# A change to a kernel

A Trainium2 kernel in raw Bass. Each change is traced through the code before it is run; then its result is given, and at the end why.

## The inputs

From the reference program:

~~~python
kernel_name = 'mk_hybrid_d2_jaxref_r8_1fa5bc'
~~~

The reference program's inputs, by name, type and shape:

~~~text
L0_attn_a_x: float32 [32, 256, 128]
L0_attn_a_ln_gamma: float32 [128]
L0_attn_a_ln_beta: float32 [128]
L0_attn_a_in_w_f: float32 [512, 128]
L0_attn_a_conv_w_f: float32 [256, 1, 4]
L0_attn_a_conv_b_f: float32 [256]
L0_attn_a_xp_w_f: float32 [40, 256]
L0_attn_a_dtp_w_f: float32 [256, 8]
L0_attn_a_dtp_b_f: float32 [256]
L0_attn_a_A_log_f: float32 [256, 16]
L0_attn_a_D_f: float32 [256]
L0_attn_a_out_w_f: float32 [128, 256]
L0_attn_a_in_w_b: float32 [512, 128]
L0_attn_a_conv_w_b: float32 [256, 1, 4]
L0_attn_a_conv_b_b: float32 [256]
L0_attn_a_xp_w_b: float32 [40, 256]
L0_attn_a_dtp_w_b: float32 [256, 8]
L0_attn_a_dtp_b_b: float32 [256]
L0_attn_a_A_log_b: float32 [256, 16]
L0_attn_a_D_b: float32 [256]
L0_attn_a_out_w_b: float32 [128, 256]
L0_attn_a_proj_w: float32 [128, 256]
L0_attn_a_proj_b: float32 [128]
L0_attn_b_A: float32 [128, 128]
L0_attn_b_B: float32 [128, 128]
L0_attn_b_C: float32 [128, 128]
L0_attn_b_gamma: float32 [128]
L0_attn_b_beta: float32 [128]
L0_ffn_dw_kernel: float32 [128, 1, 3]
L0_ffn_dw_bias: float32 [128]
L0_ffn_pw_w: float32 [128, 128]
L0_ffn_pw_b: float32 [128]
L0_ffn_router_w: float32 [8, 128]
L0_ffn_router_b: float32 [8]
L0_ffn_expert_w: float32 [8, 128, 128]
L0_ffn_expert_b: float32 [8, 128]
L0_ffn_out_w: float32 [128, 128]
L0_ffn_out_b: float32 [128]
L0_ffn_norm_w: float32 [128]
L0_ffn_ff_down_w: float32 [32, 128]
L0_ffn_ff_down_b: float32 [32]
L0_ffn_ff_up_w: float32 [128, 32]
L0_ffn_ff_up_b: float32 [128]
L1_attn_a_qkv_w: float32 [128, 384]
L1_attn_a_qkv_b: float32 [384]
L1_attn_a_rq_w: float32 [128, 32]
L1_attn_a_rq_b: float32 [32]
L1_attn_a_rkv_w: float32 [128, 64]
L1_attn_a_rkv_b: float32 [64]
L1_attn_a_rout_w: float32 [32, 128]
L1_attn_a_rout_b: float32 [128]
L1_attn_a_out_w: float32 [128, 128]
L1_attn_a_out_b: float32 [128]
L1_attn_a_gl_w: float32 [8, 1]
L1_attn_a_gr_w: float32 [8, 1]
L1_attn_b_Wq: float32 [128, 128]
L1_attn_b_Wk: float32 [128, 128]
L1_attn_b_Wv: float32 [128, 128]
L1_attn_b_Wo: float32 [128, 128]
L1_ffn_ln_gamma: float32 [128]
L1_ffn_ln_beta: float32 [128]
L1_ffn_router_w: float32 [128, 8]
L1_ffn_gate_up_w: float32 [8, 128, 1024]
L1_ffn_down_w: float32 [8, 512, 128]
L1_ffn_shared_gate_up_w: float32 [128, 256]
L1_ffn_shared_down_w: float32 [128, 128]
~~~

## The kernel

This version passes the check below. Parts that the changes do not touch are left out, as marked.

~~~python
from contextlib import ExitStack, contextmanager
import numpy as np
import concourse.bass as bass
from concourse import mybir
F32 = mybir.dt.float32
F32R = mybir.dt.float32r
BF16 = mybir.dt.bfloat16
ALU = mybir.AluOpType
ACT = mybir.ActivationFunctionType
AX_X = mybir.AxisListType.X
D = 128
NSEQ, S = 32, 256
TOK = NSEQ * S
T = 512
SEQ_T = T // S
NT = TOK // T
LEAD = 64
NST = 16
RANK = 8
NE = 8
# ... lines 21 to 39 left out
def layer_norm(nc, stage, mem, src, dst, affine=None, twice=False, residual=None, route=None):
    with ExitStack() as ctx:
# ... lines 42 to 44 left out
        ps_mean = [mem.bank[0], mem.bank[1]]
        ps_var = [mem.bank[2], mem.bank[3]]
        rstd1 = [mem.bank[4], mem.bank[5]]
        rstd = [mem.bank[6], mem.bank[7]]
        (mean_ready, centered, squared, var_ready, log_done, rstd_ready, added, scaled, shifted, logits_ready, logits_read) = ctx.enter_context(
            signals(nc, stage, "mean", "centered", "squared", "var", "log", "rstd", "added", "scaled", "shifted", "logits", "logits_read"))
# ... lines 51 to 61 left out
        def _(pe):
# ... lines 63 to 69 left out
            def logits(t):
# ... lines 71 to 189 left out
def mamba(nc, mem, X, U):
    w = mem.w
    UNITS = 2 * NT
    CHUNK, SLOTS = 2, 4
# ... lines 194 to 199 left out
    with ExitStack() as ctx:
        def sb(name, shape, dt=F32):
            return ctx.enter_context(nc.sbuf_tensor("mamba_" + name, [D, *shape], dt))
# ... lines 203 to 210 left out
        first = sb("first", [T], BF16)
        second = sb("second", [T], BF16)
        parts = sb("parts", [2, T], BF16)
# ... lines 214 to 248 left out
        def _(sp):
# ... lines 250 to 253 left out
            for q in range(UNITS):
# ... lines 255 to 260 left out
                for c in range(CHUNKS):
                    chunk = q * CHUNKS + c
                    sp.wait_ge(bu_ready, CHUNK * (chunk - SLOTS + 1) + LEAD)
                    rows = b_rows[q % 2, c * CHUNK:(c + 1) * CHUNK, :].rearrange("n t -> (n t)")
# ... lines 265 to 269 left out
        def _(pool):
# ... lines 271 to 300 left out
            def drive(q, n):
                J = NST * q + n
# ... lines 303 to 314 left out
            def weigh(J):
                pool.wait_ge(scanned, 2 * J + 2 + LEAD)
                pool.sem_inc(PASSED[0], 1)
                q, n = J // NST, J % NST
                pool.wait_ge(c_landed[q % 2], 16 * (q // 2 + 1) + LEAD)
                pool.sem_inc(PASSED[0], 1)
                c = c_rows[:, q % 2, POOLED_C.index(n), :].unsqueeze(1).to_broadcast([D, 2, T])
                nc.gpsimd.tensor_tensor(bu[:, J % BU, :, :], bu[:, J % BU, :, :], c, ALU.mult).then_inc(weighed_pool, 1)
# ... lines 323 to 325 left out
            for q in range(UNITS):
                more = q + 1 < UNITS
                for n in range(NST):
                    J = NST * q + n
# ... lines 330 to 342 left out
        def _(pe):
# ... lines 344 to 346 left out
            def convolve(q, h, half):
# ... lines 348 to 352 left out
                to = by_seq(work[position["conv", q, h] % 2])
# ... lines 354 to 358 left out
            def project_gate(q, h):
                d = q % 2
                to = by_seq(claim(("gate", q, h)))
                nc.tensor.matmul(to, w["in_" + DIRS[d]][:, 256 + h * 128:256 + (h + 1) * 128], xpad[:, d, :, PAD:PAD + S],
                                 start=True, stop=True).then_inc(work_ready, 1)
            def project_u(q):
                d = q % 2
                to = claim(("xdbl", q, 0))
# ... lines 367 to 371 left out
            def project_dt(q, h):
                to = claim(("dt", q, h))
# ... lines 374 to 400 left out
            def out(q):
                to = claim(("out", q, 0))
# ... lines 403 to 547 left out
        def _(dve):
# ... lines 549 to 557 left out
            def weigh(J):
                dve.wait_ge(c_ready, vector_until[J + 1] + LEAD)
                dve.wait_ge(scanned, 2 * J + 2 + LEAD)
                nc.vector.tensor_tensor(bu[:, J % BU, :, :], bu[:, J % BU, :, :], c_bc.unsqueeze(1).to_broadcast([D, 2, T]), ALU.mult).then_inc(weighed_vector, 1)
# ... lines 562 to 566 left out
            for q in range(UNITS):
                for n in range(NST):
                    J = NST * q + n
# ... lines 570 to 576 left out
SUB = T // 128
NB = TOK // 128
def over_experts(one):
    return one.unsqueeze(2).to_broadcast([128, NB, NE])
class Choice:
    def __init__(self, nc, ctx, stage, mem, logits):
        def sb(name, *shape):
            return ctx.enter_context(nc.sbuf_tensor(stage + "_" + name, [128, *shape], F32))
        self.nc, self.logits = nc, logits
        self.rev = mem.const["rev"].unsqueeze(1).to_broadcast([128, NB, NE])
        self.hits, self.rest = sb("hits", NB, NE), sb("rest", NB, NE)
        self.first, self.second = sb("first", NB, NE), sb("second", NB, NE)
        self.max1, self.max2, self.at1, self.at2 = sb("max1", NB), sb("max2", NB), sb("at1", NB), sb("at2", NB)
        self.power, self.total, self.w1, self.w2 = sb("power", NB), sb("total", NB), sb("w1", NB), sb("w2", NB)
        (self.step, self.gap_ready, self.power_ready) = ctx.enter_context(signals(nc, stage, "step", "gap", "power"))
    def pick(self, dve, n, of, top, at, hit):
        nc, step = self.nc, self.step
        nc.vector.tensor_reduce(top[:, :], of, AX_X, ALU.max).then_inc(step, 1)
        dve.wait_ge(step, n + 1 + LEAD)
        nc.vector.tensor_tensor(self.hits[:, :, :], of, over_experts(top[:, :]), ALU.is_equal).then_inc(step, 1)
        dve.wait_ge(step, n + 2 + LEAD)
        nc.vector.tensor_tensor(self.hits[:, :, :], self.hits[:, :, :], self.rev, ALU.mult).then_inc(step, 1)
        dve.wait_ge(step, n + 3 + LEAD)
        nc.vector.tensor_reduce(at[:, :], self.hits[:, :, :], AX_X, ALU.max).then_inc(step, 1)
        dve.wait_ge(step, n + 4 + LEAD)
        nc.vector.tensor_tensor(hit[:, :, :], self.rev, over_experts(at[:, :]), ALU.is_equal).then_inc(step, 1)
        dve.wait_ge(step, n + 5 + LEAD)
    def vector(self, dve):
        nc, step = self.nc, self.step
# ... lines 606 to 623 left out
        (weighed, done) = ctx.enter_context(signals(nc, stage + "_comb", "weighed", "done"))
# ... lines 625 to 655 left out
        def sb(name, *shape):
            return ctx.enter_context(nc.sbuf_tensor(stage + "_" + name, [D, *shape], F32))
# ... lines 658 to 660 left out
        (zeroed, padded, conv_ready, c_ready, x1_ready, stored, logits_ready, logits_read) = ctx.enter_context(signals(
            nc, stage, "zeroed", "padded", "conv", "c", "x1", "stored", "logits", "logits_read"))
# ... lines 663 to 734 left out
def split_comb(nc, dve, comb, rest, parts, split):
# ... lines 736 to 739 left out
    nc.vector.tensor_copy(parts[:, :, NE:2 * NE], rest).then_inc(split, 1)
    dve.wait_ge(split, 3 + LEAD)
    nc.vector.tensor_tensor(parts[:, :, 2 * NE:3 * NE], rest, parts[:, :, NE:2 * NE], ALU.subtract).then_inc(split, 1)
# ... lines 743 to 748 left out
def l0_experts(nc, stage, mem, U, comb):
    w = mem.w
    PAIRS = NE // 2
    with ExitStack() as ctx:
        def sb(name, *shape, dt=F32):
# ... lines 754 to 768 stand in the diff
        @block.gpsimd
        def _(pool):
# ... lines 771 to 777 stand in the diff
                nc.gpsimd.tensor_tensor(x[:, s, 1, :], U[:, cols(t)], x[:, s, 0, :], ALU.subtract).then_inc(x_ready, 1)
            def tile(t, s, last):
                for p in range(PAIRS):
                    pool.wait_ge(weighed_ready, NE * t + 2 * p + 2 + LEAD)
                    pool.sem_inc(PASSED[0], 1)
                    nc.gpsimd.tensor_tensor(weighed[:, 2 * p, :], weighed[:, 2 * p, :], weighed[:, 2 * p + 1, :], ALU.add).then_inc(paired, 1)
                    if p == 0 and not last:
# ... lines 785 to 790 stand in the diff
            tiles_with_next(pool, tile)
        @block.tensor
        def _(pe):
            def turn(t, s):
                pe.wait_ge(parts_copied, t + 1 + LEAD)
# ... lines 796 to 802 stand in the diff
                    pe.wait_ge(x_ready, t + 1 + LEAD)
                pe.wait_ge(ye_ready, NE * t + e - 1 + LEAD)
                high, low = mem.expert_high[:, e * D:(e + 1) * D], mem.expert_low[:, e * D:(e + 1) * D]
                nc.tensor.matmul(mem.bank[e % 2], high, x[:, s, 0, :], start=True, stop=False)
                nc.tensor.matmul(mem.bank[e % 2], high, x[:, s, 1, :], start=False, stop=False)
                nc.tensor.matmul(mem.bank[e % 2], low, x[:, s, 0, :], start=False, stop=True).then_inc(expert_ready, 1)
            def spread(t, s, e):
# ... lines 810 to 816 stand in the diff
                pe.wait_ge(out_read, t - 1 + LEAD)
                nc.tensor.matmul(mem.bank[4 + s], w["out"], total[:, s, :], start=True, stop=True).then_inc(out_ready, 1)
            def tile(t, s, last):
                for e in range(NE):
                    expert(t, s, e)
                    spread(t, s, e)
# ... lines 823 to 829 left out
        @block.scalar
        def _(act):
# ... lines 832 to 838 stand in the diff
                nc.scalar.activation(x[:, s, 0, :], U[:, cols(t)], ACT.Identity).then_inc(x_high, 1)
            def tile(t, s, last):
                for e in range(NE):
                    act.wait_ge(expert_ready, NE * t + e + 1 + LEAD)
                    act.wait_ge(weighed_ready, NE * t + e - 1 + LEAD)
                    nc.scalar.activation(ye[:, e % 2, :], mem.bank[e % 2], ACT.Silu, bias=w["expert_b"][:, e:e + 1]).then_inc(ye_ready, 1)
# ... lines 845 to 852 left out
        def _(dve):
            def weigh(t, e):
                dve.wait_ge(ye_ready, NE * t + e + 1 + LEAD)
                dve.wait_ge(spread_ready, NE * t + e + 1 + LEAD)
                nc.vector.tensor_tensor(weighed[:, e, :], ye[:, e % 2, :], mem.bank[2 + e % 2], ALU.mult).then_inc(weighed_ready, 1)
# ... lines 858 to 885 left out
def rms_norm(nc, stage, mem, U, weight):
    with ExitStack() as ctx:
        def sb(name, *shape):
            return ctx.enter_context(nc.sbuf_tensor(stage + "_" + name, [D, *shape], F32))
        sq, logv = sb("sq", 2, T), sb("logv", 2, T)
        rstd = [mem.bank[2], mem.bank[3]]
# ... lines 892 to 965 left out
def l0_ffn(nc, stage, mem, X, U):
    with ExitStack() as ctx:
        logits = ctx.enter_context(nc.sbuf_tensor(stage + "_logits", [128, NB, NE], F32))
# ... lines 969 to 976 left out
def rnn(nc, mem, U, H, split):
    w = mem.w
    with ExitStack() as ctx:
# ... lines 980 to 994 left out
        def _(pe):
# ... lines 996 to 998 left out
            def chunk(c, par, more):
                for k in range(STEPS):
# ... lines 1001 to 1003 left out
                    first = isinstance(c, int) and c == 0 and k == 0
# ... lines 1005 to 1040 left out
def project_add(nc, stage, mem, weight, src, dst, bias=None):
# ... lines 1042 to 1068 left out
def recurrent(nc, mem, X, U, split):
    layer_norm(nc, "rnn_ln", mem, X, U)
    with nc.sbuf_tensor("H", [D, TOK], F32) as H:
# ... lines 1072 to 1079 left out
NBLK = 2 * TOK // BLK + NE - 1
ROW = D + 4
QUART = BLK // 128
GU = 2 * F
# ... lines 1084 to 1106 left out
class SplitExperts:
    SLOTS = 3
    def __init__(self, nc, ctx, mem, dram, where):
        self.nc, self.mem, self.dram, self.where = nc, mem, dram, where
        mem.moe, mem.moe_where = dram, where
        mem.shared = ctx.enter_context(nc.sbuf_tensor("shared_parts", [D, 2, 2, 128], F32R))
        mem.shared_down = ctx.enter_context(nc.sbuf_tensor("shared_down", [D, D], F32))
    def allocate(self, ctx):
        nc = self.nc
        self.whole = ctx.enter_context(nc.sbuf_tensor("split_whole", [D, self.SLOTS, GU], F32))
        self.parts = ctx.enter_context(nc.sbuf_tensor("split_parts", [D, self.SLOTS, 2, GU], F32R))
# ... lines 1118 to 1158 left out
            nc.gpsimd.tensor_tensor(self.parts_of(i, 1), self.whole[:, i % SLOTS, 0:self.columns(i)[1]], self.parts_of(i, 0), ALU.subtract).then_inc(self.done, 1)
class Routing:
    pass
# ... lines 1162 to 1168 stand in the diff
    w = mem.w
    PICKED, PLACED = 11, 20
    with ExitStack() as ctx:
        def sb(name, *shape):
            return ctx.enter_context(nc.sbuf_tensor(stage + "_" + name, [128, *shape], F32))
        sq, logv = sb("sq", 2, T), sb("logv", 2, T)
        hits, rest = sb("hits", GB, NE), sb("rest", GB, NE)
        first, second = sb("first", GB, NE), sb("second", GB, NE)
        max1, max2, at2 = sb("max1", GB), sb("max2", GB), sb("at2", GB)
        power, total = sb("power", GB), sb("total", GB)
        chosen, restart, place, running = sb("chosen", NE, GB), sb("restart", NE, GB), sb("place", NE, GB), sb("running", NE, GB)
        slots, seen, base = sb("slots", 2, GB), sb("seen", NE), sb("base", NE)
        past = sb("past", NE, CHUNKS_OF)
# ... lines 1182 to 1188 stand in the diff
             "small_read", "made", "slots", "meta", "rows_turned", "rows_taken", "summed", "planned"))
        block = ctx.enter_context(nc.Block())
        by_token = lambda ap: ap.rearrange("p e j -> p j e")
# ... lines 1192 to 1197 stand in the diff
            return (t - 4) // GT if t >= 4 and t % GT == 0 and (t - 4) // GT < NG else None
        @block.gpsimd
        def _(pool):
            nc.gpsimd.memset(restart[:, :, :], 1.0).then_inc(made, 1)
            nc.gpsimd.memset(ones[:, :], 1.0).then_inc(made, 1)
            nc.gpsimd.memset(seen[:, :], 0.0).then_inc(made, 1)
# ... lines 1204 to 1206 left out
            nc.gpsimd.tensor_copy(plan.sent[:, :, D + 3], w["rows"]).then_inc(made, 1)
            pool.wait_ge(made, 5 + LEAD)
            pool.sem_inc(PASSED[0], 1)
            for t in range(FRONT):
                pool.wait_ge(rows_taken, t + 1 + LEAD)
                pool.sem_inc(PASSED[0], 1)
                pool.wait_ge(slots_ready, t // GT + 1 + LEAD)
                pool.sem_inc(PASSED[0], 1)
                pool.wait_ge(meta_ready, t // GT + 1 + LEAD)
                pool.sem_inc(PASSED[0], 1)
                plan.scatter(t)
        @block.tensor
        def _(pe):
            def mean(t):
                pe.wait_ge(centered, t - 1 + LEAD)
                nc.tensor.matmul(ps_mean[t % 2], mem.avg, src[:, cols(t)], start=True, stop=True).then_inc(mean_ready, 1)
            def var(t):
                pe.wait_ge(squared, t + 1 + LEAD)
                pe.wait_ge(log_done, t - 1 + LEAD)
# ... lines 1226 to 1265 stand in the diff
                act.wait_ge(centered, t + 1 + LEAD)
                act.wait_ge(var_ready, t - 1 + LEAD)
                nc.scalar.activation(sq[:, t % 2, :], dst[:, cols(t)], ACT.Square).then_inc(squared, 1)
            def rsqrt(t):
                act.wait_ge(var_ready, t + 1 + LEAD)
                nc.scalar.activation(logv[:, t % 2, :], ps_var[t % 2], ACT.Ln, bias=mem.eps2, scale=1.0 + EPS).then_inc(log_done, 1)
                act.wait_ge(log_done, t + 1 + LEAD)
                act.wait_ge(scaled, t + LEAD)
# ... lines 1274 to 1280 stand in the diff
                nc.scalar.activation(power[:, :], power[:, :], ACT.Exp).then_inc(power_ready, 1)
            nc.scalar.preload_act_table_set(LN_AND_EXP)
            square(0)
            for t in range(NT + 3):
                if t + 1 < NT:
# ... lines 1286 to 1295 stand in the diff
                dve.wait_ge(mean_ready, t + 1 + LEAD)
                nc.vector.tensor_tensor(dst[:, cols(t)], src[:, cols(t)], ps_mean[t % 2], ALU.subtract).then_inc(centered, 1)
            def scale(t):
                dve.wait_ge(rstd_ready, t + 1 + LEAD)
                dve.wait_ge(squared, t + 1 + LEAD)
                nc.vector.scalar_tensor_tensor(dst[:, cols(t)], dst[:, cols(t)], affine[0], rstd, ALU.mult, ALU.mult).then_inc(scaled, 1)
                dve.wait_ge(scaled, t + 1 + LEAD)
                nc.vector.tensor_scalar(dst[:, cols(t)], dst[:, cols(t)], affine[1], None, ALU.add).then_inc(shifted, 1)
            def pick(n, of, top, at, hit):
                nc.vector.tensor_reduce(top, of, AX_X, ALU.max).then_inc(step, 1)
                dve.wait_ge(step, n + 1 + LEAD)
                nc.vector.tensor_tensor(hits[:, :, :], of, over_e(top), ALU.is_equal).then_inc(step, 1)
                dve.wait_ge(step, n + 2 + LEAD)
                nc.vector.tensor_tensor(hits[:, :, :], hits[:, :, :], rev, ALU.mult).then_inc(step, 1)
                dve.wait_ge(step, n + 3 + LEAD)
                nc.vector.tensor_reduce(at, hits[:, :, :], AX_X, ALU.max).then_inc(step, 1)
# ... lines 1312 to 1323 stand in the diff
                nc.vector.tensor_tensor(power[:, :], max2[:, :], max1[:, :], ALU.subtract).then_inc(gap_ready, 1)
                nc.vector.tensor_tensor(by_token(chosen[:, :, :]), first[:, :, :], second[:, :, :], ALU.add).then_inc(step, 1)
                dve.wait_ge(made, 5 + LEAD)
                dve.wait_ge(step, n + 12 + LEAD)
# ... lines 1328 to 1335 stand in the diff
                nc.vector.tensor_tensor(place[:, :, :], place[:, :, :], base[:, :].unsqueeze(2).to_broadcast([128, NE, GB]), ALU.add).then_inc(step, 1)
                dve.wait_ge(step, n + 16 + LEAD)
                nc.vector.tensor_tensor(first[:, :, :], first[:, :, :], by_token(place[:, :, :]), ALU.mult).then_inc(step, 1)
                nc.vector.tensor_tensor(second[:, :, :], second[:, :, :], by_token(place[:, :, :]), ALU.mult).then_inc(step, 1)
                dve.wait_ge(step, n + 17 + LEAD)
                nc.vector.tensor_reduce(slots[:, 0, :], first[:, :, :], AX_X, ALU.add).then_inc(step, 1)
                dve.wait_ge(step, n + 18 + LEAD)
                nc.vector.tensor_reduce(slots[:, 1, :], second[:, :, :], AX_X, ALU.add).then_inc(step, 1)
                dve.wait_ge(step, n + PLACED + LEAD)
                nc.vector.tensor_copy(plan.slots[:, :, subs], slots[:, :, :]).then_inc(slots_ready, 1)
            def weight(g):
                subs = slice(g * GB, (g + 1) * GB)
                dve.wait_ge(power_ready, g + 1 + LEAD)
                nc.vector.tensor_scalar(total[:, :], power[:, :], 1.0, None, ALU.add).then_inc(planned, 1)
                dve.wait_ge(planned, 2 * g + 1 + LEAD)
                nc.vector.reciprocal(plan.sent[:, subs, D], total[:, :]).then_inc(planned, 1)
                dve.wait_ge(planned, 2 * g + 2 + LEAD)
                nc.vector.tensor_tensor(plan.sent[:, subs, D + 1], power[:, :], plan.sent[:, subs, D], ALU.mult).then_inc(meta_ready, 1)
            def plan_blocks():
                n = 2 * NG
# ... lines 1356 to 1362 stand in the diff
                dve.wait_ge(planned, n + 2 + LEAD)
                nc.vector.tensor_reduce(needed[:, :], past[:, :, :], AX_X, ALU.add).then_inc(planned, 1)
                dve.wait_ge(planned, n + 3 + LEAD)
                nc.vector.tensor_tensor_scan(ends[:, :], ones[:, :], needed[:, :], 0.0, ALU.mult, ALU.add).then_inc(planned, 1)
                dve.wait_ge(planned, n + 4 + LEAD)
                nc.vector.tensor_tensor(starts[:, :], ends[:, :], needed[:, :], ALU.subtract).then_inc(planned, 1)
                nc.vector.tensor_tensor(open_[:, :, :], over_blocks(ends[:, :]), ordinals, ALU.is_le).then_inc(planned, 1)
                dve.wait_ge(planned, n + 6 + LEAD)
                nc.vector.tensor_tensor(begun[:, :, :], over_blocks(starts[:, :]), ordinals, ALU.is_le).then_inc(planned, 1)
                nc.vector.tensor_reduce(expert[:, :], open_[:, :, :], AX_X, ALU.add).then_inc(planned, 1)
                dve.wait_ge(planned, n + 8 + LEAD)
                nc.vector.tensor_tensor(begun[:, :, :], begun[:, :, :], open_[:, :, :], ALU.subtract).then_inc(planned, 1)
                nc.vector.tensor_scalar(expert[:, :], expert[:, :], float(NE - 1), None, ALU.min).then_inc(planned, 1)
                dve.wait_ge(planned, n + 10 + LEAD)
                nc.vector.tensor_tensor(open_[:, :, :], begun[:, :, :], over_blocks(starts[:, :]), ALU.mult).then_inc(planned, 1)
                nc.vector.tensor_tensor(begun[:, :, :], begun[:, :, :], over_blocks(counts[:, :]), ALU.mult).then_inc(planned, 1)
                dve.wait_ge(planned, n + 12 + LEAD)
                nc.vector.tensor_reduce(begin[:, :], open_[:, :, :], AX_X, ALU.add).then_inc(planned, 1)
                nc.vector.tensor_reduce(held[:, :], begun[:, :, :], AX_X, ALU.add).then_inc(planned, 1)
                dve.wait_ge(planned, n + 14 + LEAD)
                nc.vector.tensor_tensor(chunk[:, :], w["blocks"], begin[:, :], ALU.subtract).then_inc(planned, 1)
                dve.wait_ge(planned, n + 15 + LEAD)
                nc.vector.scalar_tensor_tensor(plan.limit[:, :], chunk[:, :], -float(BLK), held[:, :], ALU.mult, ALU.add)
                nc.vector.tensor_scalar(chunk[:, :], chunk[:, :], float(CHUNKS_OF - 1), None, ALU.min).then_inc(planned, 1)
                dve.wait_ge(planned, n + 16 + LEAD)
                nc.vector.scalar_tensor_tensor(plan.block[:, :], expert[:, :], float(CHUNKS_OF), chunk[:, :], ALU.mult, ALU.add)
                nc.vector.tensor_copy(plan.expert[:, :], expert[:, :])
                nc.vector.tensor_scalar(plan.mark[:, :], expert[:, :], -1.0, float(NE), ALU.mult, ALU.add)
# ... lines 1391 to 1404 stand in the diff
    G = len(chunks)
    results, parts_dram = mem.scratch["results"], mem.scratch["gate_up"]
    blocks_of_pairs = mem.scratch["pairs"].rearrange("(n r) c -> n r c", r=BLK)
    with ExitStack() as ctx:
        def sb(name, *shape, dt=F32):
            return ctx.enter_context(nc.sbuf_tensor(stage + "_" + name, [D, *shape], dt))
# ... lines 1411 to 1690 left out
def l1_ffn(nc, stage, mem, X, U, out=None):
    with ExitStack() as ctx:
        plan = Routing()
        plan.sent = ctx.enter_context(nc.sbuf_tensor(stage + "_sent", [128, NB, ROW], F32))
        plan.slots = ctx.enter_context(nc.sbuf_tensor(stage + "_slots", [128, 2, NB], mybir.dt.uint32))
        plan.mark = ctx.enter_context(nc.sbuf_tensor(stage + "_mark", [128, NBLK], F32))
        plan.limit = ctx.enter_context(nc.sbuf_tensor(stage + "_limit", [128, NBLK], F32))
        plan.expert = ctx.enter_context(nc.sbuf_tensor(stage + "_expert", [128, NBLK], mybir.dt.int32))
        plan.block = ctx.enter_context(nc.sbuf_tensor(stage + "_block", [128, NBLK], mybir.dt.int32))
        plan.scattered = ctx.enter_context(from_zero(nc, stage + "_scattered", *"0123"))
# ... lines 1701 to 1705 left out
        plan.scatter = scatter
        l1_front(nc, stage + "_front", mem, X, U, (mem.w["l1_gamma"], mem.w["l1_beta"]), plan)
        l1_experts(nc, stage + "_moe", mem, X, U, plan, out)
HEADS, HD = 16, 8
LHEADS, LD = 4, 32
LAT = 64
POOLED = S // LAT
QB = 2
SCALE = float(HD) ** -0.5
class GateMix:
    def __init__(self, mem):
        self.mem = mem
    def allocate(self, nc, ctx, stage):
        def sb(name, *shape):
            return ctx.enter_context(nc.sbuf_tensor(stage + "_" + name, [128, *shape], F32))
        self.nc = nc
        self.lat = sb("lat_tile", 2, T)
        self.both = sb("both", QB, 2, D)
# ... lines 1724 to 1733 left out
        tile, at = s // 4, s % 4 * 128
# ... lines 1735 to 1744 left out
        nc, both = self.nc, self.both[:, s % QB, :, :]
# ... lines 1746 to 1763 left out
    def finish(self, dve, s, heads_ready):
        nc, z, both = self.nc, self.z[:, s % QB, :], self.both[:, s % QB, :, :]
# ... lines 1766 to 1768 left out
        nc.vector.tensor_tensor(by_head, by_head, z.unsqueeze(2).to_broadcast([128, HEADS, HD]), ALU.mult).then_inc(self.scaled, 1)
        dve.wait_ge(self.scaled, s + 1 + LEAD)
        nc.vector.tensor_tensor(both[:, 0, :], both[:, 0, :], both[:, 1, :], ALU.add).then_inc(heads_ready, 1)
G, GH = 4, 4
# ... lines 1773 to 1775 left out
STEPS_A = NSEQ * QB
T_LAG, O_LAG = 2, 3
def stacked_attention(nc, stage, mem, U, rope, masks, seeds, valid=None, mix=None):
    w = mem.w
    dram = mem.scratch["qk"]
# ... lines 1781 to 1787 stand in the diff
        whole = sb("whole", 2, T) if rope else None
        v = sb("v", VR, SUB, HEADS * (HD + 1) + WIDE - HD - 1)
        q_st = sb("q_st", 2, G, T, dt=F32R)
# ... lines 1791 to 1795 left out
        powers = sb("powers", PT, GH * 128)
        sums = sb("sums", 2, G * 128)
        inverse = sb("inverse", 2, G, GH)
        (work_ready, work_read, hi_ready, lo_ready, turned_ready, whole_ready, v_stored, cleared, bd_cleared, st_cleared, kst_cleared, rows_stored, s_ready, s_read, q_max_ready, q_bd_ready,
         t_ready, seeded, powers_ready, weighed, sums_ready, tok_ready, inverted, masked, heads_ready) = ctx.enter_context(signals(
# ... lines 1801 to 1809 left out
        S_BANK, T_BANK, O_BANK = (0, 1), (2, 3), (4, 6)
# ... lines 1811 to 1870 left out
        def _(sp):
# ... lines 1872 to 1875 left out
            def spread(name, to, tile, landed):
                for i in range(GH):
                    for part in range(PARTS):
                        rows = dram[tile % 2, source(name, part), 32 * i:32 * i + 32, :].rearrange("(g j) t -> j g t", g=G)
# ... lines 1880 to 1889 left out
            def spread_diagonal(b):
                if b >= 2:
                    sp.wait_ge(s_read, s_number(2 * (b - 2) + 1, 7) + 1 + LEAD)
                for i in range(GH):
                    for part in range(PARTS):
                        rows = dram[b // 2 % 2, source("k", part), 32 * i:32 * i + 32, b % 2 * S:b % 2 * S + S].rearrange("(g j) t -> j g t", g=G)
# ... lines 1896 to 1971 left out
        def _(pe):
# ... lines 1973 to 1997 left out
            def scores(s, k):
# ... lines 1999 to 2007 left out
                to = mem.bank[S_BANK[number % 2]].rearrange("p (h k) -> p h k", h=n)
# ... lines 2009 to 2018 left out
            def scores_turned(s, k):
# ... lines 2020 to 2026 left out
                to = mem.bank[T_BANK[number % 2]].rearrange("p (h q) -> p h q", h=GH)
# ... lines 2028 to 2038 left out
            def weigh(s, k):
                b, qb = place(s)
                tile, in_b, _ = in_tile(s)
                g, c = t_units(s)[k]
                number = t_number(s, k)
                if k == 0:
                    pe.wait_ge(sums_ready, s - 1 + LEAD)
                    pe.wait_ge(v_stored, tile + 1 + LEAD)
                pe.wait_ge(powers_ready, number + 1 + LEAD)
                for i in range(GH):
                    at = (GH * i + g) * (HD + 1)
                    last = nc.tensor.matmul(mem.psum[32 * i:32 * i + WIDE, O_BANK[s % 2], g * 128:(g + 1) * 128],
                                            v[:, tile % VR, in_b * QB + c, at:at + WIDE], powers[:, number % PT, i * 128:(i + 1) * 128],
                                            start=(c == 0), stop=(c == qb), skip_group_check=True)
                last.then_inc(weighed, 1)
            def turn_sums(s):
# ... lines 2055 to 2057 left out
                for g in range(G):
                    last = nc.tensor.transpose(tok[:, g * 128:(g + 1) * 128], sums[:, s % 2, g * 128:(g + 1) * 128], mem.ident)
# ... lines 2060 to 2062 left out
            pending = []
            for s in range(LAST):
                for part, ks in enumerate(quarters(s)):
                    for k in ks:
                        if k < len(s_units(s)):
                            scores(s, k)
                        if k < len(t_units(s - T_LAG)):
                            scores_turned(s - T_LAG, k)
# ... lines 2071 to 2078 stand in the diff
                        use_work(use)
        @block.scalar
        def _(act):
            def high(name, tile):
                a = "qk".index(name)
                act.wait_ge(rows_stored, 16 * tile + LEAD)
                if rope:
                    act.wait_ge(whole_ready, 2 * tile + a + 1 + LEAD)
                    act.sem_inc(PASSED[0], 1)
                    nc.scalar.activation(qk[:, a, 0, :], whole[:, a, :], ACT.Identity).then_inc(hi_ready, 1)
                else:
                    act.wait_ge(work_ready, taken((name, tile)) + LEAD)
                    nc.scalar.activation(qk[:, a, 0, :], bank_of((name, tile)), ACT.Identity, bias=w["qk_b"][:, a:a + 1]).then_inc(hi_ready, 1)
# ... lines 2092 to 2114 left out
            for i in range(GH):
                for part in range(PARTS):
                    rows = dram[0, source("k", part), 32 * i:32 * i + 32, 0:S].rearrange("(g j) t -> j g t", g=G)
# ... lines 2118 to 2141 left out
        def _(dve):
# ... lines 2143 to 2155 left out
            def take_v(tile):
# ... lines 2157 to 2159 left out
                to = v[:, tile % VR, :, 0:HEADS * (HD + 1)].rearrange("p a (h e) -> p a h e", h=HEADS)[:, :, :, 0:HD]
# ... lines 2161 to 2251 left out
def latent_attention(nc, mem, U):
    w = mem.w
    NLAT = NSEQ * LAT
    with ExitStack() as ctx:
        def sb(name, *shape, dt=F32):
            return ctx.enter_context(nc.sbuf_tensor("lat_" + name, [128, *shape], dt))
# ... lines 2258 to 2269 left out
        rows = sb("out_rows", 2, T)
# ... lines 2271 to 2276 left out
        T_BANK = (3, 4)
# ... lines 2278 to 2316 left out
        def _(pe):
# ... lines 2318 to 2331 left out
            def scores(u):
# ... lines 2333 to 2338 left out
                to = s_bank.rearrange("p (a h k) -> p a h k", a=QB, h=LHEADS)
# ... lines 2340 to 2351 left out
            def scores_turned(u):
                pe.wait_ge(q_bd_ready, u + 1 + LEAD)
                for qb in range(QB):
                    pe.wait_ge(powers_ready, 2 * u + qb - 1 + LEAD)
                    to = mem.psum[0:LAT, T_BANK[qb], :].rearrange("p (h q) -> p h q", h=LHEADS)
# ... lines 2357 to 2359 left out
            def weigh(u):
                pe.wait_ge(sums_ready, u + LEAD)
                if u == 0:
                    pe.wait_ge(v_stored, 2 + LEAD)
                    pe.wait_ge(cleared, 2 + LEAD)
                pe.wait_ge(powers_ready, 2 * u + 2 + LEAD)
                for qb in range(QB):
                    for i in range(LHEADS):
                        last = nc.tensor.matmul(o_bank[32 * i:32 * i + HD + 1, qb * 128:(qb + 1) * 128], v[0:LAT, u, i, :],
                                                powers[0:LAT, (2 * u + qb) % 4, i * 128:(i + 1) * 128], start=True, stop=True, skip_group_check=True)
                last.then_inc(weighed, 1)
# ... lines 2371 to 2612 left out
def attention_masks():
    q, k = np.arange(128)[:, None], np.arange(128)[None, :]
    latent = np.concatenate([np.arange(LAT)[None, :] < (q + qb * 128) // POOLED for qb in range(QB)], axis=1)
    seen = np.stack([k <= q, k < q, (k >= q) & (k >= 1), latent, k >= q, k > q], axis=1)
# ... lines 2617 to 2634 left out
def pack(parts):
    where, at = {}, 0
# ... lines 2637 to 2640 left out
    for name, a in parts.items():
        rows, lo, hi = where[name]
# ... lines 2643 to 2647 left out
def program(nc, x_in, consts, consts16, packs, scratch, out):
    with ExitStack() as ctx:
        mem = Memory()
        PASSED[:] = [nc.alloc_semaphore("waits_passed")]
        mem.psum = ctx.enter_context(nc.psum_tensor("psum", [D, 8, T], F32))
        mem.bank = [mem.psum[:, b, :] for b in range(8)]
        X = ctx.enter_context(nc.sbuf_tensor("X", [D, TOK], F32))
        U = ctx.enter_context(nc.sbuf_tensor("U", [D, TOK], F32))
        held, const = load_weights(nc, ctx, "consts", consts[0], consts[1])
        mem.ident, mem.avg = const["ident"], const["avg"]
        mem.eps, mem.eps2, mem.one = const["eps"], const["eps2"], const["one"]
        mem.zero, mem.w, mem.const = const["zero"], {}, const
# ... lines 2660 to 2685 left out
        mem.ident16, mem.masks, mem.one_hot = held16[:, 0, :], held16[:, 1:7, :], held16[:, 7, :]
        mem.sel = held16[:, 7, NE:NE + 2 * NST]
# ... lines 2688 to 2714 left out
        split = SplitExperts(nc, ctx, mem, *packs["l1_moe"])
# ... lines 2716 to 2730 left out
def kernel(**inputs):
# ... lines 2732 to 2753 left out
    scratch = {
        "pairs": nc.dram_tensor("pairs", (NE * TOK, ROW), F32).ap(),
        "b_rows": nc.dram_tensor("b_rows", (2, 2 * NST, T), F32).ap(),
# ... lines 2757 to 2764 left out
~~~

## The check

Each version is built for the chip and then run in the instruction-level simulator with its race detector on. The run must end, and the outputs must be finite and agree with the reference within bounds. A version can fail by a data race, a semaphore race, a deadlock, NaN or inf, wrong values, a read of memory that it has not written, or a refusal by the build. The simulator fills memory that was never written with NaN and refuses most reads of bytes that still belong to an earlier tile.

## Change 1, to the kernel above

~~~diff
--- before.py
+++ after.py
@@ -754,15 +754,15 @@
             return ctx.enter_context(nc.sbuf_tensor(stage + "_" + name, [D, *shape], dt))
         rest = sb("rest", NB, NE)
         parts = sb("parts", NB, 3 * NE, dt=BF16)
-        tile_parts = sb("tile_parts", SUB, 3 * NE, dt=BF16)
+        tile_parts = sb("tile_parts", SUB, 128, dt=BF16)
         rows = sb("rows", 2, T, dt=BF16)
         x = sb("x", 2, 2, T, dt=F32R)
         ye = sb("ye", 2, T)
         weighed = sb("weighed", NE, T)
         total = sb("total", 2, T)
-        (split, parts_copied, turned, rows_ready, x_high, x_ready, ye_ready, expert_ready, spread_ready, weighed_ready, paired, summed,
+        (blank, split, parts_copied, turned, rows_ready, x_high, x_ready, ye_ready, expert_ready, spread_ready, weighed_ready, paired, summed,
          out_ready, out_read) = ctx.enter_context(signals(
-             nc, stage, "split", "parts_copied", "turned", "rows", "x_high", "x", "ye", "expert", "spread", "weighed", "paired",
+             nc, stage, "blank", "split", "parts_copied", "turned", "rows", "x_high", "x", "ye", "expert", "spread", "weighed", "paired",
              "summed", "out", "out_read"))
         block = ctx.enter_context(nc.Block())
         SUMS = PAIRS - 1
@@ -771,7 +771,7 @@
             def copy_parts(t):
                 pool.wait_ge(turned, t + LEAD)
                 pool.sem_inc(PASSED[0], 1)
-                nc.gpsimd.tensor_copy(tile_parts[:, :, :], parts[:, bass.ds(t * SUB, SUB), :]).then_inc(parts_copied, 1)
+                nc.gpsimd.tensor_copy(tile_parts[:, :, 0:3 * NE], parts[:, bass.ds(t * SUB, SUB), :]).then_inc(parts_copied, 1)
             def x_low(t, s):
                 pool.wait_ge(x_high, t + 1 + LEAD)
                 pool.sem_inc(PASSED[0], 1)
@@ -785,6 +785,8 @@
                         copy_parts(t + 1)
                     if p == 1 and not last:
                         x_low(t + 1, 1 - s)
+            nc.gpsimd.memset(tile_parts[:, :, :], 0.0).then_inc(blank, 1)
+            pool.wait_ge(blank, 1 + LEAD)
             pool.wait_ge(split, 4 + LEAD)
             copy_parts(0)
             x_low(0, 0)
@@ -796,7 +798,7 @@
                 pe.wait_ge(rows_ready, t + LEAD)
                 pe.sem_inc(PASSED[0], 1)
                 for j in range(SUB):
-                    last = nc.tensor.matmul(mem.bank[6][0:3 * NE, j * 128:(j + 1) * 128], tile_parts[:, j, :], mem.ident16, start=True, stop=True)
+                    last = nc.tensor.matmul(mem.bank[6][:, j * 128:(j + 1) * 128], tile_parts[:, j, :], mem.ident16, start=True, stop=True)
                 last.then_inc(turned, 1)
             def expert(t, s, e):
                 if e == 0:
@@ -810,7 +812,7 @@
                 pe.wait_ge(rows_ready, t + 1 + LEAD)
                 pe.wait_ge(weighed_ready, NE * t + e - 1 + LEAD)
                 pe.sem_inc(PASSED[0], 1)
-                nc.tensor.matmul(mem.bank[2 + e % 2], mem.one_hot[0:3 * NE, e:e + 1].to_broadcast([3 * NE, 128]), rows[0:3 * NE, s, :],
+                nc.tensor.matmul(mem.bank[2 + e % 2], mem.one_hot[:, e:e + 1].to_broadcast([D, 128]), rows[:, s, :],
                                  start=True, stop=True).then_inc(spread_ready, 1)
             def project(t, s):
                 pe.wait_ge(summed, SUMS * (t + 1) + LEAD)
@@ -832,7 +834,7 @@
             def take_rows(t, s):
                 act.wait_ge(turned, t + 1 + LEAD)
                 act.wait_ge(spread_ready, NE * (t - 1) + LEAD)
-                nc.scalar.activation(rows[0:3 * NE, s, :], mem.bank[6][0:3 * NE, :], ACT.Identity).then_inc(rows_ready, 1)
+                nc.scalar.activation(rows[:, s, :], mem.bank[6], ACT.Identity).then_inc(rows_ready, 1)
             def take_x_high(t, s):
                 act.wait_ge(expert_ready, NE * (t - 1) + LEAD)
                 act.sem_inc(PASSED[0], 1)
@@ -1162,7 +1164,7 @@
 GT = 2
 GB = GT * SUB
 NG = NT // GT
-FRONT = 6
+FRONT = 7
 SCATTERS = 4
 CHUNKS_OF = TOK // BLK
 def l1_front(nc, stage, mem, src, dst, affine, plan):
@@ -1182,7 +1184,7 @@
         counts, needed, ends, starts, ones = sb("counts", NE), sb("needed", NE), sb("ends", NE), sb("starts", NE), sb("ones", NE)
         open_, begun = sb("open", NBLK, NE), sb("begun", NBLK, NE)
         expert, begin, held, chunk = sb("of_block", NBLK), sb("begin", NBLK), sb("held", NBLK), sb("chunk", NBLK)
-        ps_mean, ps_var, rstd, small = [mem.bank[0], mem.bank[1]], [mem.bank[2], mem.bank[3]], mem.bank[4], mem.bank[5]
+        ps_mean, ps_var, rstd, small = [mem.bank[0], mem.bank[1]], [mem.bank[2], mem.bank[3]], mem.bank[4], [mem.bank[5], mem.bank[7]]
         (mean_ready, centered, squared, var_ready, log_done, rstd_ready, scaled, shifted, logits_ready, step, gap_ready, power_ready, counted, prefixed,
          small_read, made, slots_ready, meta_ready, rows_turned, rows_taken, summed, planned) = ctx.enter_context(signals(
              nc, stage, "mean", "centered", "squared", "var", "log", "rstd", "scaled", "shifted", "logits", "step", "gap", "power", "counted", "prefixed",
@@ -1192,6 +1194,8 @@
         flat = lambda ap: ap.rearrange("p e j -> p (e j)")
         over_e = lambda one: one.unsqueeze(2).to_broadcast([128, GB, NE])
         rev = mem.const["rev"].unsqueeze(1).to_broadcast([128, GB, NE])
+        def prefixes(g):
+            return small[g % 2][:, GB * NE:GB * NE + NE]
         def picked_at(t):
             return (t - 3) // GT if t >= 3 and t % GT == 1 and (t - 3) // GT < NG else None
         def weighted_at(t):
@@ -1226,40 +1230,40 @@
                 nc.tensor.matmul(ps_var[t % 2], mem.avg, sq[:, t % 2, :], start=True, stop=True).then_inc(var_ready, 1)
             def turn_rows(t):
                 pe.wait_ge(shifted, t + 1 + LEAD)
-                pe.wait_ge(rows_taken, t - 1 + LEAD)
+                pe.wait_ge(rows_taken, t + LEAD)
                 for j in range(SUB):
                     at = t * T + j * 128
-                    last = nc.tensor.transpose(mem.bank[6 + t % 2][:, j * 128:(j + 1) * 128], dst[:, at:at + 128], mem.ident)
+                    last = nc.tensor.transpose(mem.bank[6][:, j * 128:(j + 1) * 128], dst[:, at:at + 128], mem.ident)
                 last.then_inc(rows_turned, 1)
             def logits(t):
                 pe.wait_ge(shifted, t + 1 + LEAD)
-                pe.wait_ge(small_read, t // GT + LEAD)
+                pe.wait_ge(small_read, t // GT - 1 + LEAD)
                 for j in range(SUB):
                     at, to = t * T + j * 128, (t % GT * SUB + j) * NE
-                    last = nc.tensor.matmul(small[:, to:to + NE], dst[:, at:at + 128], w["l1_router"], start=True, stop=True)
+                    last = nc.tensor.matmul(small[t // GT % 2][:, to:to + NE], dst[:, at:at + 128], w["l1_router"], start=True, stop=True)
                 last.then_inc(logits_ready, 1)
             def prefix(g):
                 pe.wait_ge(counted, g + 1 + LEAD)
                 pe.wait_ge(made, 5 + LEAD)
-                to = small[:, GB * NE:GB * NE + NE]
+                to = prefixes(g)
                 nc.tensor.matmul(to, w["before"], running[:, :, GB - 1], start=True, stop=False)
                 nc.tensor.matmul(to, w["all"], seen[:, :], start=False, stop=True).then_inc(prefixed, 1)
             mean(0)
             mean(1)
-            for t in range(NT + 2):
+            for t in range(NT + 3):
                 if t + 2 < NT:
                     mean(t + 2)
                 if t < NT:
                     var(t)
                 if 1 <= t <= NT:
                     turn_rows(t - 1)
-                if picked_at(t) is not None:
-                    prefix(picked_at(t))
+                if weighted_at(t) is not None:
+                    prefix(weighted_at(t))
                 if 1 <= t <= NT:
                     logits(t - 1)
             pe.wait_ge(step, PLACED * NG + LEAD)
             pe.wait_ge(small_read, NG + LEAD)
-            nc.tensor.matmul(small[:, 0:NE], w["all"], seen[:, :], start=True, stop=True).then_inc(summed, 1)
+            nc.tensor.matmul(small[0][:, 0:NE], w["all"], seen[:, :], start=True, stop=True).then_inc(summed, 1)
         @block.scalar
         def _(act):
             def square(t):
@@ -1274,7 +1278,7 @@
                 nc.scalar.activation(rstd, logv[:, t % 2, :], ACT.Exp, scale=-0.5).then_inc(rstd_ready, 1)
             def take_rows(t):
                 act.wait_ge(rows_turned, t + 1 + LEAD)
-                nc.scalar.activation(plan.sent[:, t * SUB:(t + 1) * SUB, 0:D], mem.bank[6 + t % 2].rearrange("p (s d) -> p s d", s=SUB),
+                nc.scalar.activation(plan.sent[:, t * SUB:(t + 1) * SUB, 0:D], mem.bank[6].rearrange("p (s d) -> p s d", s=SUB),
                                      ACT.Identity).then_inc(rows_taken, 1)
             def raise_gap(g):
                 act.wait_ge(gap_ready, g + 1 + LEAD)
@@ -1286,10 +1290,10 @@
                     square(t + 1)
                 if t < NT:
                     rsqrt(t)
-                if picked_at(t) is not None:
-                    raise_gap(picked_at(t))
                 if 1 <= t <= NT:
                     take_rows(t - 1)
+                if weighted_at(t) is not None:
+                    raise_gap(weighted_at(t))
         @block.vector
         def _(dve):
             def center(t):
@@ -1312,12 +1316,15 @@
                 dve.wait_ge(step, n + 4 + LEAD)
                 nc.vector.tensor_tensor(hit[:, :, :], rev, over_e(at), ALU.is_equal).then_inc(step, 1)
                 dve.wait_ge(step, n + 5 + LEAD)
-            def choose(g):
+            def logits_of(g):
+                return small[g % 2][:, 0:GB * NE].rearrange("p (j e) -> p j e", j=GB)
+            def choose_first(g):
+                subs = slice(g * GB, (g + 1) * GB)
+                dve.wait_ge(logits_ready, GT * (g + 1) + LEAD)
+                pick(PLACED * g, logits_of(g), max1[:, :], plan.sent[:, subs, D + 2], first)
+            def choose_second(g):
                 n = PLACED * g
-                subs = slice(g * GB, (g + 1) * GB)
-                logits = small[:, 0:GB * NE].rearrange("p (j e) -> p j e", j=GB)
-                dve.wait_ge(logits_ready, GT * (g + 1) + LEAD)
-                pick(n, logits, max1[:, :], plan.sent[:, subs, D + 2], first)
+                logits = logits_of(g)
                 nc.vector.scalar_tensor_tensor(rest[:, :, :], first[:, :, :], -1e30, logits, ALU.mult, ALU.add).then_inc(step, 1)
                 dve.wait_ge(step, n + 6 + LEAD)
                 pick(n + 6, rest[:, :, :], max2[:, :], at2[:, :], second)
@@ -1328,8 +1335,11 @@
                 nc.vector.tensor_tensor_scan(flat(running[:, :, :]), flat(restart[:, :, :]), flat(chosen[:, :, :]), 0.0, ALU.mult, ALU.add).then_inc(counted, 1)
                 dve.wait_ge(counted, g + 1 + LEAD)
                 nc.vector.tensor_tensor(place[:, :, :], running[:, :, :], chosen[:, :, :], ALU.subtract).then_inc(step, 1)
+            def put(g):
+                n = PLACED * g
+                subs = slice(g * GB, (g + 1) * GB)
                 dve.wait_ge(prefixed, g + 1 + LEAD)
-                nc.vector.tensor_tensor(base[:, :], small[:, GB * NE:GB * NE + NE], w["regions"], ALU.add).then_inc(step, 1)
+                nc.vector.tensor_tensor(base[:, :], prefixes(g), w["regions"], ALU.add).then_inc(step, 1)
                 nc.vector.tensor_tensor(seen[:, :], seen[:, :], running[:, :, GB - 1], ALU.add).then_inc(step, 1)
                 dve.wait_ge(step, n + 14 + LEAD)
                 dve.sem_inc(small_read, 1)
@@ -1356,7 +1366,7 @@
                 over_blocks = lambda of_e: of_e.unsqueeze(1).to_broadcast([128, NBLK, NE])
                 ordinals = w["blocks"].unsqueeze(2).to_broadcast([128, NBLK, NE])
                 dve.wait_ge(summed, 1 + LEAD)
-                nc.vector.tensor_copy(counts[:, :], small[:, 0:NE]).then_inc(planned, 1)
+                nc.vector.tensor_copy(counts[:, :], small[0][:, 0:NE]).then_inc(planned, 1)
                 dve.wait_ge(planned, n + 1 + LEAD)
                 starts_of = w["starts"].unsqueeze(1).to_broadcast([128, NE, CHUNKS_OF])
                 nc.vector.tensor_tensor(past[:, :, :], counts[:, :].unsqueeze(2).to_broadcast([128, NE, CHUNKS_OF]), starts_of, ALU.is_gt).then_inc(planned, 1)
@@ -1391,14 +1401,18 @@
             center(0)
             center(1)
             for t in range(NT + 3):
-                if weighted_at(t) is not None:
-                    weight(weighted_at(t))
                 if t + 2 < NT:
                     center(t + 2)
+                if picked_at(t) is not None:
+                    choose_first(picked_at(t))
+                if weighted_at(t) is not None:
+                    put(weighted_at(t))
                 if t < NT:
                     scale(t)
                 if picked_at(t) is not None:
-                    choose(picked_at(t))
+                    choose_second(picked_at(t))
+                if weighted_at(t) is not None:
+                    weight(weighted_at(t))
             plan_blocks()
 def l1_experts(nc, stage, mem, X, U, plan, out=None):
     chunks = [("shared", t, 0) for t in range(NT)] + [("block", b, c) for b in range(NBLK) for c in range(CH)]
@@ -1781,7 +1795,7 @@
     with ExitStack() as ctx:
         def sb(name, *shape, dt=F32):
             return ctx.enter_context(nc.sbuf_tensor(stage + "_" + name, [128, *shape], dt))
-        PT = 4
+        PT = 6
         VR = 3
         qk = sb("qk", 2, 2, T, dt=F32R)
         turned = sb("rope", 2, 2, T) if rope else None
@@ -2071,8 +2085,9 @@
                             pending.append((s - T_LAG, k))
                         if k == 0 and 1 <= s <= STEPS_A:
                             turn_max(s - 1)
-                        while len(pending) > (2 if s < STEPS_A + T_LAG else 0):
-                            weigh(*pending.pop(0))
+                        if len(pending) > 3 or s >= STEPS_A + T_LAG:
+                            for _ in range(2 if s < STEPS_A + T_LAG else len(pending)):
+                                weigh(*pending.pop(0))
                     if part == 2 and 0 <= s - O_LAG < STEPS_A:
                         turn_sums(s - O_LAG)
                     for use in work_uses(s, part):
~~~

### Trace

1. The diff, in its order.
   - l0_experts: `tile_parts` grows from 24 to 128 bf16 columns. A semaphore `blank` and a Pool memset are added. The turn matmul and the read of bank 6 go to 128 partitions, and the spread contracts over 128 partitions.
   - `FRONT` goes from 6 to 7.
   - l1_front: `small` becomes banks 5 and 7, and `turn_rows` uses bank 6 only. The `small_read` and `rows_taken` waits shift. `prefix` and `raise_gap` move to `weighted_at`, and the PE loop runs to NT+3. `choose` splits into `choose_first`, `choose_second` and `put`; `weight` moves to the end of the trip.
   - stacked_attention: `PT` goes from 4 to 6, and `weigh` is popped in pairs.

2. Names in l0_experts: the tuple and the string list each hold 15 entries, with `blank` first in both, so every semaphore keeps its meaning.

3. Who writes the new 104 columns of `tile_parts`? `memset(tile_parts[:, :, :], 0.0).then_inc(blank, 1)` covers all 4x128. The next line, `pool.wait_ge(blank, 1 + LEAD)`, precedes copy_parts(0), which overwrites columns 0:24. The Trainium skill warns that consecutive Pool instructions do not synchronise the cores; here the wait stands between the two writes. PE reads only after `parts_copied` t+1, which is incremented after that wait. Later copies touch 0:24 only, so the zeros stay.

4. Bank 6 in l0_experts: four matmuls with 128 stationary columns write 128 partitions x 512 columns. ACT then reads the whole bank into `rows[:, s, :]`, all 128 partitions, after `turned` t+1. The next turn waits for `rows_ready` t. Banks 0-1, 2-3 and 4-5 serve the other products, so bank 6 is alone. All operands stay bf16.

5. Could one_hot rows 24 to 127 spoil the spread? Rows 24 to 127 of `rows` are exact zeros, so any finite one_hot value adds zero. `mem.one_hot` is `held16[:, 7, :]`, and `mem.sel` is cut from the same slab on all partitions. Its load is left out; nothing printed shows an unwritten row.

6. l1_front indices: NT=16, GT=2, GB=8, NG=8. `picked_at` gives 3→0, 5→1, 17→7. `weighted_at` gives 4→0, 6→1, 18→7. The PE loop now ends at 18, so prefix(7) is issued.

7. Step count per group: the first pick makes 5, rest 6, the second pick 11, chosen 12, place 13. In `put`, base makes 14, seen 15, place plus base 16, the two products 17 and 18, the reductions 19 and 20. That matches `PLACED = 20`. Between choose_first(g) and choose_second(g) only scale(t) runs, which does not use `step`, and put(g) comes before choose_first(g+1). The waits at n+14 and n+16 still cover base and place.

8. Can the new order hang? At t=4 the DVE does center(6), then put(0), which waits `prefixed` 1. PE at t=4 does mean(6), needing `centered` 5 (DVE trip 2). var(4) needs `squared` 5 (ACT trip 3) and `log_done` 3. turn_rows(3) needs `shifted` 4 (DVE trip 3) and `rows_taken` 3 (ACT trip 3). prefix(0) needs `counted` 1 from choose_second(0), DVE trip 3. None of these needs a later DVE instruction. ACT trip 4 does rsqrt(4), waiting `scaled` 4 from trip 3, then take_rows(3), then raise_gap(0), whose `gap_ready` comes from trip 3. scale(4) and weight(0) follow. The same pattern holds at t=18, where only put(7), prefix(7), raise_gap(7) and weight(7) remain.

9. Do PE and DVE meet in bank 5 or 7? choose_first(0) and choose_second(0) read bank 5 in trip 3, while PE writes logits(2) and logits(3) to bank 7. prefix(0) writes bank 5 columns 64:72 only after `counted`, which follows the last logits read. put(0) reads them after `prefixed`. logits(4), again bank 5, waits `small_read` 2-1=1, incremented after base was read at step 14. logits(15) waits 6, from put(5) at trip 14. The final matmul into bank 5 waits `small_read` 8 and `step` 160. Bank by bank, the accesses alternate behind a semaphore, as the Trainium skill's PSUM rule requires. The start flag of prefix clears bits only; logits need no later accumulation.

10. Bank 6 with a single slot: turn_rows(t) waits `rows_taken` t, so take_rows(t-1) has finished. `running` is rewritten by choose_second(g+1) only after put(g) waited for prefix(g). `seen` is updated after `prefixed`, and prefix(g+1) comes after put(g) waited for step 20.

11. Scatters: t=6 waits `rows_taken` 7, `slots_ready` 4 and `meta_ready` 4, all from put(3) and weight(3) at trip 10. Inside the block no other engine waits for Pool beyond `made`, so nothing blocks there. The remaining scatters in l1_experts are left out; whether they follow `FRONT` cannot be seen.

12. Attention pops: the printed unit pairs (g, c) with G=4 and c up to qb give 4 or 8 units per step. From empty, the lengths go 1, 2, 3, 4→2, and each later pair of units ends at 2. At step s, k=0 makes 3 and k=1 makes 4, whereupon the last two units of s-3 are weighed. The old loop also finished them at k=1. turn_sums(s-3) comes at part 2, so its `sums_ready` does not come later. From s=66 `len(pending)` empties the list.

13. scores_turned(m) waits `powers_ready` m-1, itself or through `seeded`. When unit m is issued at least m-3 have been weighed. A six-slot reuse of exp(m-2) needs m-7 weighed, and even four slots need m-5, so both hold. The line where ACT waits for the slot is left out.

14. Space: `powers` grows by 2x512x4 = 4096 bytes per partition. The attention total cannot be formed, since several buffers are left out. `tile_parts` adds 832 bytes.

15. Weighing: no printed line gives a race, a hang or an unwritten read. The riskiest new access is logits(t) into the bank that put(g) reads, closed by `pe.wait_ge(small_read, t // GT - 1 + LEAD)`. The residual doubts are the 4 KiB of `powers` and unseen uses of `FRONT` and `PT`. The forecast is that the version passes.

Verdict before the run: it passes the check (chance of passing: 80 in 100).

### Result

The version passed the check. It also gave the right result on a Trainium2 chip.

## Why change 1 passed

A near version failed with a data race:

~~~text
PsumBankConflict: PSUM bank conflict (core 0): PE WRITE(psum) and the earlier DVE READ(psum) both use PSUM bank 5, partitions 0-31, and nothing orders them: the earlier instruction is DVE instruction #3671 and engine PE is only synchronized with DVE instructions through #3669.
Prior Instruction I-38095 : DVE TensorReduce wait:S[ffn3_front_logits]>=66 out=[dt.float32@ffn3_front_max1_set:[[8, 128], [1, 8]]] in=[dt.float32@psum_set+2560:[[4096, 128], [8, 8], [1, 8]]] op=AluOpType.max axis=AxisListType.X  update:S[ffn3_front_step]++1
[cut]
~~~

From that version to this one (the hunks that bear on the fault; 2 others are left out):

~~~diff
--- before.py
+++ after.py
@@ -1185,5 +1185,5 @@
         open_, begun = sb("open", NBLK, NE), sb("begun", NBLK, NE)
         expert, begin, held, chunk = sb("of_block", NBLK), sb("begin", NBLK), sb("held", NBLK), sb("chunk", NBLK)
-        ps_mean, ps_var, rstd, small = [mem.bank[0], mem.bank[1]], [mem.bank[2], mem.bank[3]], mem.bank[4], mem.bank[5]
+        ps_mean, ps_var, rstd, small = [mem.bank[0], mem.bank[1]], [mem.bank[2], mem.bank[3]], mem.bank[4], [mem.bank[5], mem.bank[7]]
         (mean_ready, centered, squared, var_ready, log_done, rstd_ready, scaled, shifted, logits_ready, step, gap_ready, power_ready, counted, prefixed,
          small_read, made, slots_ready, meta_ready, rows_turned, rows_taken, summed, planned) = ctx.enter_context(signals(
@@ -1195,8 +1195,6 @@
         over_e = lambda one: one.unsqueeze(2).to_broadcast([128, GB, NE])
         rev = mem.const["rev"].unsqueeze(1).to_broadcast([128, GB, NE])
-        HALF = 256
         def prefixes(g):
-            at = g % 2 * HALF + GB * NE
-            return small[:, at:at + NE]
+            return small[g % 2][:, GB * NE:GB * NE + NE]
         def picked_at(t):
             return (t - 3) // GT if t >= 3 and t % GT == 1 and (t - 3) // GT < NG else None
@@ -1233,8 +1231,8 @@
             def turn_rows(t):
                 pe.wait_ge(shifted, t + 1 + LEAD)
-                pe.wait_ge(rows_taken, t - 1 + LEAD)
+                pe.wait_ge(rows_taken, t + LEAD)
                 for j in range(SUB):
                     at = t * T + j * 128
-                    last = nc.tensor.transpose(mem.bank[6 + t % 2][:, j * 128:(j + 1) * 128], dst[:, at:at + 128], mem.ident)
+                    last = nc.tensor.transpose(mem.bank[6][:, j * 128:(j + 1) * 128], dst[:, at:at + 128], mem.ident)
                 last.then_inc(rows_turned, 1)
             def logits(t):
@@ -1242,6 +1240,6 @@
                 pe.wait_ge(small_read, t // GT - 1 + LEAD)
                 for j in range(SUB):
-                    at, to = t * T + j * 128, t // GT % 2 * HALF + (t % GT * SUB + j) * NE
-                    last = nc.tensor.matmul(small[:, to:to + NE], dst[:, at:at + 128], w["l1_router"], start=True, stop=True)
+                    at, to = t * T + j * 128, (t % GT * SUB + j) * NE
+                    last = nc.tensor.matmul(small[t // GT % 2][:, to:to + NE], dst[:, at:at + 128], w["l1_router"], start=True, stop=True)
                 last.then_inc(logits_ready, 1)
             def prefix(g):
@@ -1281,5 +1279,5 @@
             def take_rows(t):
                 act.wait_ge(rows_turned, t + 1 + LEAD)
-                nc.scalar.activation(plan.sent[:, t * SUB:(t + 1) * SUB, 0:D], mem.bank[6 + t % 2].rearrange("p (s d) -> p s d", s=SUB),
+                nc.scalar.activation(plan.sent[:, t * SUB:(t + 1) * SUB, 0:D], mem.bank[6].rearrange("p (s d) -> p s d", s=SUB),
                                      ACT.Identity).then_inc(rows_taken, 1)
             def raise_gap(g):
@@ -1320,5 +1318,5 @@
                 dve.wait_ge(step, n + 5 + LEAD)
             def logits_of(g):
-                return small[:, g % 2 * HALF:g % 2 * HALF + GB * NE].rearrange("p (j e) -> p j e", j=GB)
+                return small[g % 2][:, 0:GB * NE].rearrange("p (j e) -> p j e", j=GB)
             def choose_first(g):
                 subs = slice(g * GB, (g + 1) * GB)
~~~

The likeliest break is `logits(2)` writing while `choose_first(0)` still reduces group 0. The new wait `pe.wait_ge(small_read, t // GT - 1 + LEAD)` is 0 above LEAD for t = 2, so `small_read` holds nothing back. `logits(2)` also waits for `shifted` 3, from `scale(2)` in DVE trip 2, but `choose_first(0)` comes in trip 3. Nothing orders the two.

They are kept apart by place: `small` is `[mem.bank[5], mem.bank[7]]`, and `small[t // GT % 2]` sends group 1 to bank 7 while `small[0]` is read. Bank 7 is free because `turn_rows` and `take_rows` now use `mem.bank[6]` alone, with `pe.wait_ge(rows_taken, t + LEAD)`.

The near version put both groups in bank 5, with `HALF = 256` columns between them. Its message names a DVE TensorReduce into `ffn3_front_max1` after `ffn3_front_logits` reached 66, that is 64 + 2, so g = 0. The PE instruction is cut off; it is likely `logits(2)`. The columns were disjoint, but the message and the Trainium skill's PSUM page both count a conflict by bank and quadrant, not by address.

Reuse of a bank is ordered: `logits(4)` waits for `small_read` 1, raised in `put(0)`. Before the change, `logits(2)` itself waited for `small_read` 1.

The trace in hindsight. The forecast was right. Step 9 decided it: it put `logits(2)` and `logits(3)` in bank 7 beside the group 0 reads, and found `logits(4)` waiting for 1, `logits(15)` for 6 and the last matmul for 8 and 160; all recount. Step 15 named the put(g) pair as riskiest; the near run shows the `choose_first` reduce as the more exposed one, which step 9 had covered.

Step 11 is false in one clause: `rows_taken` 7 does not come from `put(3)` and `weight(3)` but from `take_rows(6)` on ACT at trip 7; only `slots_ready` 4 and `meta_ready` 4 come from trip 10, so its conclusion stands. Step 13's "scores_turned(m) waits powers_ready m-1" rests on left-out lines: that wait is printed only in another form in `latent_attention`. Step 12's 4 or 8 units rest on the unprinted `t_units`, and step 5 on an unprinted load. The result settles the doubts over `FRONT`, `PT`, the 4096 added bytes and the one_hot rows for this version.

To carry over. When a PSUM buffer is doubled and its reuse wait loosened by one group, check that the two halves lie in different banks, or in different quadrants of one, since disjoint columns of one bank still conflict; check too that the bank taken over was freed by its former user.
